# A change to a kernel

A Trainium2 kernel in Tile for eight cores. Each change is traced through the code before it is run; then its result is given, and at the end why.

## The inputs

From the reference program:

~~~python
kernel_name = 'mk_audio_tower_d1_tok_audfeat768_r4_e9f6dd'
~~~

The reference program's inputs, by name, type and shape, before any split over the cores:

~~~text
x: bfloat16 [8, 1024, 192]
L0_tok_w: bfloat16 [192, 1]
L0_tok_b: bfloat16 [1]
L0_attn_Wq: bfloat16 [4, 192, 192]
L0_attn_bq: bfloat16 [4, 192]
L0_attn_Wk: bfloat16 [4, 192, 192]
L0_attn_bk: bfloat16 [4, 192]
L0_attn_Wv: bfloat16 [4, 192, 192]
L0_attn_bv: bfloat16 [4, 192]
L0_attn_Wc: bfloat16 [4, 192, 192]
L0_attn_bc: bfloat16 [4, 192]
L0_attn_Wo: bfloat16 [4, 192, 192]
L0_attn_bo: bfloat16 [4, 192]
L0_attn_g1: bfloat16 [4, 192]
L0_attn_b1: bfloat16 [4, 192]
L0_attn_Wi: bfloat16 [4, 192, 768]
L0_attn_bi: bfloat16 [4, 768]
L0_attn_Wo2: bfloat16 [4, 768, 192]
L0_attn_bo2: bfloat16 [4, 192]
L0_attn_g2: bfloat16 [4, 192]
L0_attn_b2: bfloat16 [4, 192]
L0_ffn_enc_w: bfloat16 [192, 64]
L0_ffn_enc_b: bfloat16 [64]
L0_ffn_sw_w: bfloat16 [64, 8]
L0_ffn_sw_b: bfloat16 [8]
L0_ffn_w1: bfloat16 [8, 192, 64]
L0_ffn_b1: bfloat16 [8, 64]
L0_ffn_w2: bfloat16 [8, 64, 192]
L0_ffn_b2: bfloat16 [8, 192]
~~~

## The kernel

This version passes the check below.

~~~python
import math
from concourse import bass, mybir
import concourse.tile as tile
F32 = mybir.dt.float32
BF = mybir.dt.bfloat16
HF = mybir.dt.float16
I32 = mybir.dt.int32
AF = mybir.ActivationFunctionType
ALU = mybir.AluOpType
AX = mybir.AxisListType
L, H, D, DH, F = 4, 12, 192, 16, 768
NTOK, S = 1024, 717
NB = 6
HW = (384, 333)
QS = 384
ROWS = (128, 128, 128, 128, 128, 77)
SHIFT = 16.0
HP = 6
def input_shard_spec():
    return {"x": (("core_a", "core_b", "hbm"), None, None)}
class K:
    def __init__(self, tc, ins, outs):
        self.tc, self.nc, self.ins, self.outs = tc, tc.nc, ins, outs
    def mm(self, out, lhsT, rhs, start, stop):
        self.nc.tensor.matmul(out, lhsT=lhsT, rhs=rhs, start=start, stop=stop)
    def tr_(self, out, in_, ident):
        self.nc.tensor.transpose(out, in_, ident)
    def st(self, shape, dt, name):
        return self.cp.tile(shape, dt, name=name)
    def t_bank(self):
        return self.pp.tile([128, 512], F32, tag="t", bufs=2, name="t_ps")
    def s_bank(self):
        return self.pp.tile([128, 2, 512], F32, tag="s", bufs=2, name="s_ps")
    def tr_bank(self, dt):
        return self.pp.tile([128, 1024], dt, tag="tr", bufs=1, name="tr_ps")
    def dma(self, out, in_):
        if self.early:
            self.ndma += 1
            self.nc.sync.dma_start(out=out, in_=in_)
        else:
            self.nc.gpsimd.dma_start(out=out, in_=in_)
    def weight_tiles(self):
        w = {}
        for nm, shape in (("WA", [128, 2, D]), ("WB", [128, 2, D]), ("SA", [128, 2, D]), ("SB", [128, 2, D]),
                          ("PA", [128, 2, 3, 128]), ("PB", [128, 2, 3, 128]), ("WoA", [128, D]), ("WoB", [128, D]), ("RBo", [128, D]),
                          ("RBo2", [128, D]), ("WiA", [128, F]), ("WiB", [128, F]), ("W2", [128, 6, D])):
            w[nm] = self.st(shape, BF, "w" + nm)
        z = self.nc.gpsimd
        for nm in ("WB", "SB", "WoB", "RBo", "RBo2", "WiB"):
            z.memset(w[nm][0:64], 0.0)
        for nm in ("PA", "PB"):
            z.memset(w[nm][:], 0.0)
        for m, v in ((0, -4.0 * SHIFT), (1, 1.0)):
            z.memset(w["PB"][0:1, m].rearrange("p g (a d) -> p (g a) d", a=4)[:, :, 16:17], v)
        for nm in ("RBo", "RBo2"):
            z.memset(w[nm][64:128, 0:128], 0.0)
            self.nc.gpsimd.tensor_copy(w[nm][64:128, 128:192], self.idf[64:128, 64:128])
        self.w = w
    def load_proj(self, l):
        ins, dma, w = self.ins, self.dma, self.w
        for tA, tB, names in (("SA", "SB", "qk"), ("WA", "WB", "cv")):
            for m, nm in enumerate(names):
                a = ins["L0_attn_W" + nm]
                dma(w[tA][:, m], a[l, 0:128, :])
                dma(w[tB][64:128, m], a[l, 128:192, :])
                dma(w[tB][0:1, m], ins["L0_attn_b" + nm][l:l + 1, :])
        for src, dst in ((w["SA"], w["PA"]), (w["SB"], w["PB"])):
            for m in range(2):
                self.nc.gpsimd.tensor_copy(dst[:, m].rearrange("p g (a d) -> p (g a) d", a=4)[:, :, 0:DH],
                                           src[:, m].rearrange("p (h d) -> p h d", d=DH))
    def load_ffn(self, l):
        ins, dma, w = self.ins, self.dma, self.w
        dma(w["WoA"][:], ins["L0_attn_Wo"][l, 0:128, :])
        dma(w["WoB"][64:128], ins["L0_attn_Wo"][l, 128:192, :])
        dma(w["RBo"][0:1], ins["L0_attn_bo"][l:l + 1, :])
        dma(w["WiA"][:], ins["L0_attn_Wi"][l, 0:128, :])
        dma(w["WiB"][64:128], ins["L0_attn_Wi"][l, 128:192, :])
        dma(w["RBo2"][0:1], ins["L0_attn_bo2"][l:l + 1, :])
        dma(w["W2"][:], ins["L0_attn_Wo2"][l].rearrange("(k p) n -> p k n", p=128))
    def load(self):
        nc, ins = self.nc, self.ins
        st = self.st
        self.early, self.ndma, self.ahead = True, 0, 100
        ab = [t[:].rearrange("p r h c -> p (r h c)") for t in self.E1AB]
        gg = [t[:].rearrange("p r h c -> p (r h c)") for t in self.G]
        self.x_sb = ab[0].bitcast(BF)[:, 0:8 * D].rearrange("p (j d) -> p j d", j=8)
        self.oh = [ab[1 + j // 3].bitcast(BF)[:, (j % 3) * 768:(j % 3 + 1) * 768] for j in range(8)]
        self.sB = ab[4][:, 0:2048].bitcast(F32)
        self.sS = ab[5][:, 0:2048].bitcast(F32)
        self.jk = [gg[0][:, 0:1024], gg[1][:, 0:1024], gg[2][:, 0:1024], gg[3][:, 0:1024]]
        self.m2 = gg[0][:, 1024:2048].rearrange("p (a b) -> p a b", a=8)
        self.iota = gg[1].bitcast(HF)[:, 1024:1792]
        self.w_b = gg[2][:, 1024:1024 + D]
        xv = ins["x"][0].rearrange("(p j) d -> p j d", j=8)
        nc.sync.dma_start(out=self.x_sb[:, 0:4], in_=xv[:, 0:4])
        nc.scalar.dma_start(out=self.w_b, in_=ins["L0_tok_w"][:, 0].partition_broadcast(128))
        nc.sync.dma_start(out=self.x_sb[:, 4:8], in_=xv[:, 4:8])
        self.tokb = st([128, 1], BF, "tokb")
        nc.scalar.dma_start(out=self.tokb[:], in_=ins["L0_tok_b"][:].partition_broadcast(128))
        self.qM = st([128, 3, 4, QS], HF, "qM")
        self.cM = st([128, 3, 4, QS], BF, "cM")
        nc.vector.memset(self.qM[:], 0.0)
        self.idf = st([128, 128], F32, "idf")
        nc.gpsimd.memset(self.idf[:], 0.0)
        nc.gpsimd.affine_select(out=self.idf[:], in_=self.idf[:], pattern=[[-1, 128]], compare_op=ALU.not_equal,
                                fill=1.0, base=0, channel_multiplier=1)
        self.idh = st([128, 128], HF, "idh")
        self.idb = st([128, 128], BF, "idb")
        nc.gpsimd.tensor_copy(self.idh[:], self.idf[:])
        nc.gpsimd.tensor_copy(self.idb[:], self.idf[:])
        nc.gpsimd.memset(self.m2, 0.5)
        nc.gpsimd.affine_select(out=self.m2, in_=self.m2, pattern=[[0, 8], [-1, 128]], compare_op=ALU.is_gt,
                                fill=-0.5, base=0, channel_multiplier=1)
        self.m8 = st([128, 8, 8], F32, "m8")
        nc.gpsimd.memset(self.m8[:], 1.0)
        nc.gpsimd.affine_select(out=self.m8[:], in_=self.m8[:], pattern=[[1, 8], [-1, 8]], compare_op=ALU.is_gt,
                                fill=0.0, base=0, channel_multiplier=0)
        nc.gpsimd.iota(self.iota, pattern=[[1, 768]], base=0, channel_multiplier=0, allow_small_or_imprecise_dtypes=True)
        self.negI = st([128, 128], BF, "negI")
        nc.gpsimd.tensor_scalar(self.negI[:], self.idf[:], -1.0, None, op0=ALU.mult)
        self.ones1 = st([128, 1], F32, "ones1")
        nc.gpsimd.memset(self.ones1[:], 1.0)
        self.mhalf = st([128, 3], F32, "mhalf")
        nc.gpsimd.memset(self.mhalf[:], -0.5)
        self.iota8 = st([128, 3, 8], F32, "iota8")
        nc.gpsimd.iota(self.iota8[:], pattern=[[0, 3], [1, 8]], base=0, channel_multiplier=0, allow_small_or_imprecise_dtypes=True)
    def load2(self):
        nc, ins, st = self.nc, self.ins, self.st
        dma = self.dma
        nc.gpsimd.memset(self.cM[:], 0.0)
        self.weight_tiles()
        self.load_proj(0)
        self.load_ffn(0)
        z = nc.gpsimd
        self.RX = st([128, D], BF, "RX")
        z.memset(self.RX[:], 0.0)
        z.tensor_copy(self.RX[64:128, 128:192], self.idf[64:128, 64:128])
        pv = st([64, 128], BF, "pvrows")
        pw = st([32, 128], BF, "pwrows")
        nc.gpsimd.memset(pv[:], 0.0)
        nc.gpsimd.memset(pw[:], 0.0)
        dma(pv[0:24, :], ins["L0_attn_bi"][:, :].rearrange("l (k p) -> (l k) p", p=128))
        for i, nm in enumerate(("g1", "b1", "g2", "b2")):
            a = ins["L0_attn_" + nm]
            dma(pv[24 + 4 * i:28 + 4 * i, :], a[:, 0:128])
            dma(pw[4 * i:4 * i + 4, 64:128], a[:, 128:192])
        dma(pv[40:44, :], ins["L0_ffn_b1"][:, :].rearrange("(c e) r -> c (e r)", e=2))
        dma(pw[16:17, 0:64], ins["L0_ffn_enc_b"][:].unsqueeze(0))
        self.pvrows, self.pwrows = pv, pw
        self.encA = st([128, 64], BF, "encA")
        self.encB = st([128, 64], BF, "encB")
        z.memset(self.encB[0:64], 0.0)
        dma(self.encA[:], ins["L0_ffn_enc_w"][0:128, :])
        dma(self.encB[64:128], ins["L0_ffn_enc_w"][128:192, :])
        self.sw = st([65, 8], BF, "sw")
        dma(self.sw[0:64, :], ins["L0_ffn_sw_w"][:, :])
        dma(self.sw[64:65, :], ins["L0_ffn_sw_b"][:].unsqueeze(0))
        self.w1A = st([128, 8, 64], BF, "w1A")
        self.w1B = st([128, 8, 64], BF, "w1B")
        z.memset(self.w1B[0:64], 0.0)
        w1 = ins["L0_ffn_w1"]
        dma(self.w1A[:], w1[:, 0:128, :].rearrange("e d r -> d e r"))
        dma(self.w1B[64:128], w1[:, 128:192, :].rearrange("e d r -> d e r"))
        self.w2 = st([128, 4, D], BF, "w2")
        dma(self.w2[:], ins["L0_ffn_w2"][:, :, :].rearrange("(c e) r d -> (e r) c d", e=2))
        self.b2 = st([8, D], BF, "b2")
        dma(self.b2[:], ins["L0_ffn_b2"][:, :])
        z = nc.gpsimd
        self.xT = [(st([128, QS], HF, f"xTA{h}"), st([128, QS], HF, f"xTB{h}")) for h in range(2)]
        self.aT = [(st([128, QS], HF, "aTA"), st([128, QS], HF, "aTB"))] * 2
        self.cxT = [(st([128, QS], HF, "cxTA"), st([128, QS], HF, "cxTB"))] * 2
        self.hT = [st([128, 6, QS], HF, "hT")] * 2
        for A, B in (self.xT[0], self.xT[1], self.aT[0]):
            z.memset(A[:, 320:], 0.0)
            z.memset(B[:], 0.0)
            z.memset(B[0:1, :], 1.0)
        z.memset(self.cxT[0][0][:, 320:], 0.0)
        z.memset(self.cxT[0][1][:], 0.0)
        k1, c1, v1 = st([128, 3, QS], HF, "kTB"), st([128, 3, QS], BF, "cTB"), st([128, 3, H, 17], HF, "VB")
        self.kT = [[st([128, 3, QS], HF, f"kTA{p}"), k1] for p in range(2)]
        self.qT = [st([128, 3, QS], HF, f"qT{h}") for h in range(2)]
        z.memset(self.qT[1][:, :, 320:], 0.0)
        self.cT = [[st([128, 3, QS], BF, f"cTA{p}"), c1] for p in range(2)]
        self.V = [[st([128, 3, H, 17], HF, f"VA{p}"), v1] for p in range(2)]
        for p in range(2):
            for h in range(2 - p):
                z.memset(self.V[p][h][:, :, :, 16:17], 2.0)
                if h:
                    z.memset(self.kT[p][h][:, :, 320:], 0.0)
                    z.memset(self.cT[p][h][:, :, 320:], 0.0)
        self.cn = st([128, 3, H, 32], BF, "cn")
        z.memset(self.cn[:, :, :, 16:], 0.0)
        self.recs = st([128, L, 2, HP, 12], F32, "recs")
        self.h_nat = st([128, NB, D], BF, "h_nat")
        self.out_nat = st([128, NB, D], BF, "out_nat")
    def e_tiles(self):
        st = lambda sh, dt, nm: self.ep.tile(sh, dt, name=nm)
        z = self.nc.gpsimd
        self.E2AA = [st([128, 3, 2, QS], BF, f"E2AA{i}") for i in range(HP)]
        self.E1AA = [st([128, 2, 768], HF, f"E1AA{i}") for i in range(HP)]
        self.ET = [st([128, 12, 128], HF, f"ET{i}") for i in range(6)]
        self.E1AB = [st([128, 3, 2, QS], HF, f"E1AB{i}") for i in range(HP)]
        self.G = [st([128, 3, 2, QS], BF, f"G{i}") for i in range(4)]
        self.E2BA = self.E2AB = [self.G[0], self.G[2]]
        self.E2BB = [self.G[1], self.G[3]]
        self.E1BB = [st([128, 2, 768], HF, f"E1BB{i}") for i in range(2)]
        for t in self.E1BB:
            z.memset(t[:], 1.0)
    def pad_cols(self):
        for t in self.E1AB + self.G:
            self.nc.gpsimd.memset(t[:, :, :, 332:], 1.0)
    def e1tba(self, i):
        return self.G[2 * i + 1][:].bitcast(HF).rearrange("p r h (l k) -> p (r h l) k", l=3)
    def consts2(self):
        nc = self.nc
        self.sel = self.st([8, 512], BF, "sel")
        nc.gpsimd.memset(self.sel[:], 1.0)
        nc.gpsimd.affine_select(out=self.sel[:], in_=self.sel[:], pattern=[[1, 512]], compare_op=ALU.is_ge,
                                fill=0.0, base=0, channel_multiplier=-64)
        nc.gpsimd.affine_select(out=self.sel[:], in_=self.sel[:], pattern=[[-1, 512]], compare_op=ALU.is_ge,
                                fill=0.0, base=63, channel_multiplier=64)
        tr = self.tr_bank(BF)
        self.tr_(tr[:, 0:64], self.pvrows[:, :], self.idb[0:64, 0:64])
        self.tr_(tr[:, 64:96], self.pwrows[:, :], self.idb[0:32, 0:32])
        self.pc = self.st([128, 64], F32, "pc")
        self.pd = self.st([128, 32], F32, "pd")
        nc.vector.tensor_copy(self.pc[:], tr[:, 0:64])
        nc.vector.tensor_copy(self.pd[:], tr[:, 64:96])
    def select(self):
        nc, wp = self.nc, self.wp
        s = wp.tile([128, 8], F32, name="s", bufs=1)
        for j in range(8):
            nc.vector.scalar_tensor_tensor(self.jk[j % 4][:, 0:D], self.x_sb[:, j], 1.0, self.w_b, op0=ALU.mult, op1=ALU.mult,
                                           accum_out=s[:, j:j + 1])
        nc.vector.tensor_scalar(s[:], s[:], self.tokb[:], None, op0=ALU.add)
        sB = self.sB.rearrange("p (a b) -> p a b", a=8)
        nc.vector.tensor_copy(sB, s[:].unsqueeze(2).broadcast_to([128, 8, 128]))
        ns = wp.tile([128, 8], F32, name="ns", bufs=1)
        nc.vector.tensor_scalar(ns[:], s[:], -1.0, None, op0=ALU.mult)
        srow = self.s_bank()
        sr = srow[:].rearrange("p a b -> p (a b)")
        for j in range(8):
            self.tr_(sr[:, j * 128:(j + 1) * 128], sB[:, j], self.idf[:])
        sS = self.sS
        nc.vector.tensor_copy(sS, sr)
        SS = wp.tile([128, 8], F32, name="SS", bufs=1)
        TC = wp.tile([128, 8], F32, name="TC", bufs=1)
        for j in range(8):
            nc.scalar.activation(self.jk[j % 2], sr, AF.Sign, bias=ns[:, j:j + 1], accum_out=SS[:, j:j + 1])
            nc.vector.scalar_tensor_tensor(self.jk[2 + j % 2], sS, s[:, j:j + 1], self.m2.rearrange("p a b -> p (a b)"),
                                           op0=ALU.is_equal, op1=ALU.mult, accum_out=TC[:, j:j + 1])
        eq = wp.tile([128, 8, 8], F32, name="eq", bufs=1)
        nc.vector.tensor_tensor(eq[:], s[:].unsqueeze(2).broadcast_to([128, 8, 8]),
                                s[:].unsqueeze(1).broadcast_to([128, 8, 8]), op=ALU.is_equal)
        nc.vector.tensor_tensor(eq[:], eq[:], self.m8[:], op=ALU.mult)
        cr = wp.tile([128, 8], F32, name="cr", bufs=1)
        nc.vector.tensor_reduce(cr[:], eq[:], axis=AX.X, op=ALU.add)
        nc.vector.tensor_tensor(TC[:], TC[:], cr[:], op=ALU.add)
        rank = wp.tile([128, 8], F32, name="rank", bufs=1)
        nc.vector.tensor_scalar(SS[:], SS[:], 0.5, 512.0, op0=ALU.mult, op1=ALU.add)
        nc.vector.tensor_tensor(rank[:], SS[:], TC[:], op=ALU.add)
        for half in range(2):
            for j in range(8):
                hs = slice(half * QS, half * QS + QS)
                nc.vector.tensor_scalar(self.oh[j][:, hs], self.iota[:, hs], rank[:, j:j + 1], None, op0=ALU.is_equal)
    def pick(self, half):
        nc = self.nc
        ys = [self.t_bank(), self.t_bank()]
        for lb in range(3):
            y = ys[lb // 2][:, (lb % 2) * D:(lb % 2 + 1) * D]
            b = half * 3 + lb
            for j in range(8):
                self.mm(y, self.oh[j][:, b * 128:(b + 1) * 128], self.x_sb[:, j], j == 0, j == 7)
        hn = self.h_nat[:, half * 3:half * 3 + 3]
        nc.vector.tensor_copy(hn[:, 0:2], ys[0][:, 0:2 * D].rearrange("p (a d) -> p a d", a=2))
        nc.vector.tensor_copy(hn[:, 2], ys[1][:, 0:D])
        self.ln_T([hn[:, 0], hn[:, 1], hn[:, 2]], half, 1e-5, None, self.xT[half])
    def ln_T(self, ys, half, eps, gb, dst):
        nc, wp = self.nc, self.wp
        n = HW[half]
        st6 = wp.tile([128, 3, 6], F32, name="st6", bufs=2)
        mv = wp.tile([128, 3, 2], F32, name="mv", bufs=2)
        for lb in range(3):
            nc.vector.bn_stats(st6[:, lb], ys[lb])
        for lb in range(3):
            nc.vector.bn_aggr(mv[:, lb], st6[:, lb])
        rstd = wp.tile([128, 3], F32, name="rstd", bufs=2)
        nc.gpsimd.tensor_scalar(rstd[:], mv[:, :, 1], eps, None, op0=ALU.add)
        nc.gpsimd.tensor_tensor(rstd[:], rstd[:], self.mhalf[:], op=ALU.pow)
        z = wp.tile([128, 3, D], HF, name="z16", bufs=2)
        for lb in range(3):
            nc.vector.tensor_scalar(z[:, lb], ys[lb], mv[:, lb, 0:1], rstd[:, lb:lb + 1],
                                    op0=ALU.subtract, op1=ALU.mult)
        self.toT(z, half, gb, dst)
    def toT(self, z, half, gb, dst):
        nc = self.nc
        n = HW[half]
        tr = self.tr_bank(HF)
        for lb in range(3):
            nr = ROWS[half * 3 + lb]
            self.tr_(tr[:, lb * 128:lb * 128 + nr], z[0:nr, lb, 0:128], self.idh[0:nr, 0:nr])
            self.tr_(tr[:, 384 + lb * 128:384 + lb * 128 + nr], z[0:nr, lb, 64:192], self.idh[0:nr, 0:nr])
        if gb is None:
            nc.vector.tensor_copy(dst[0][:, 0:n], tr[:, 0:n])
            nc.vector.tensor_copy(dst[1][64:128, 0:n], tr[64:128, 384:384 + n])
        else:
            l, gi = gb
            a, b = 24 + 4 * gi + l, 28 + 4 * gi + l
            nc.vector.tensor_scalar(dst[0][:, 0:n], tr[:, 0:n], self.pc[:, a:a + 1], self.pc[:, b:b + 1],
                                    op0=ALU.mult, op1=ALU.add)
            a, b = 4 * gi + l, 4 * gi + 4 + l
            nc.vector.tensor_scalar(dst[1][64:128, 0:n], tr[64:128, 384:384 + n], self.pd[64:128, a:a + 1], self.pd[64:128, b:b + 1],
                                    op0=ALU.mult, op1=ALU.add)
    def qkvc(self, l, half):
        nc, wp, w = self.nc, self.wp, self.w
        p = l % 2
        n = HW[half]
        xA, xB = self.xT[half]
        cn, V = self.cn, self.V[p][half]
        craw = wp.tile([128, 3, D], BF, name="craw", bufs=1)
        sqc = wp.tile([128, 3, D], BF, name="sqc", bufs=1)
        nrm = wp.tile([128, 3, H], F32, name="nrm", bufs=2)
        hd = lambda a: a.rearrange("p (h d) -> p h d", d=DH)
        first = l == 0 and half == 0
        evac = nc.scalar.copy if first else nc.vector.tensor_copy
        def keys(m, dst):
            for g in range(3):
                t = self.t_bank()
                self.mm(t[:, 0:n], w["PA"][:, m, g], xA[:, 0:n], True, False)
                self.mm(t[:, 0:n], w["PB"][:, m, g], xB[:, 0:n], False, True)
                evac(dst[:, g, 0:n], t[:, 0:n])
        with self.tc.high_priority(offset=self.ahead):
            ts = [self.t_bank(), self.t_bank()]
            ys = [ts[lb // 2][:, (lb % 2) * D:(lb % 2 + 1) * D] for lb in range(3)]
            for lb in range(3):
                cs = slice(lb * 128, lb * 128 + 128)
                self.mm(ys[lb], xA[:, cs], w["WA"][:, 0], True, False)
                self.mm(ys[lb], xB[:, cs], w["WB"][:, 0], False, True)
                evac(craw[:, lb], ys[lb])
                nc.vector.tensor_tensor(sqc[:, lb], craw[:, lb], craw[:, lb], op=ALU.mult)
                nc.vector.tensor_reduce(nrm[:, lb], hd(sqc[:, lb]), axis=AX.X, op=ALU.add)
            nf = nrm[:].rearrange("p b h -> p (b h)")
            y = wp.tile([128, 36], F32, name="nwt", bufs=2)
            tt = wp.tile([128, 36], F32, name="tt", bufs=2)
            nc.vector.tensor_scalar(y[:].bitcast(I32), nf.bitcast(I32), -0.5, 1597463007.0, op0=ALU.mult, op1=ALU.add)
            for _ in range(2):
                nc.vector.scalar_tensor_tensor(tt[:], nf, -0.5, y[:], op0=ALU.mult, op1=ALU.mult)
                nc.vector.tensor_tensor(tt[:], tt[:], y[:], op=ALU.mult)
                nc.vector.scalar_tensor_tensor(y[:], tt[:], 1.5, y[:], op0=ALU.add, op1=ALU.mult)
            nc.vector.tensor_tensor(cn[:, :, :, 0:DH], craw[:].rearrange("p b (h d) -> p b h d", d=DH),
                                    y[:].rearrange("p (b h) -> p b h", h=H).unsqueeze(3).broadcast_to([128, 3, H, DH]),
                                    op=ALU.mult)
        yield
        keys(1, self.kT[p][half])
        yield
        self.transpose_c(l, half)
        yield
        keys(0, self.qT[half])
        yield
        ts = [self.t_bank(), self.t_bank()]
        ys = [ts[lb // 2][:, (lb % 2) * D:(lb % 2 + 1) * D] for lb in range(3)]
        for lb in range(3):
            cs = slice(lb * 128, lb * 128 + 128)
            self.mm(ys[lb], xA[:, cs], w["WA"][:, 1], True, False)
            self.mm(ys[lb], xB[:, cs], w["WB"][:, 1], False, True)
        nc.vector.tensor_copy(V[:, 0:2, :, 0:DH], ts[0][:, 0:2 * D].rearrange("p (b h d) -> p b h d", b=2, d=DH))
        nc.vector.tensor_copy(V[:, 2, :, 0:DH], hd(ts[1][:, 0:D]))
        yield
    def transpose_c(self, l, half):
        nc, n = self.nc, HW[half]
        for gs in ((0, 1), (2,)):
            tr = self.tr_bank(BF)
            for gi, g in enumerate(gs):
                for lb in range(3):
                    nr = ROWS[half * 3 + lb]
                    self.tr_(tr[:, gi * QS + lb * 128:gi * QS + lb * 128 + nr],
                             self.cn[0:nr, lb, 4 * g:4 * g + 4].rearrange("p h d -> p (h d)"), self.idb[0:nr, 0:nr])
            ng = len(gs)
            nc.vector.tensor_copy(self.cT[l % 2][half][:, gs[0]:gs[0] + ng, 0:n],
                                  tr[:, 0:ng * QS].rearrange("p (t q) -> p t q", t=ng)[:, :, 0:n])
    def masks(self, which, l, half):
        src = self.qT[half] if which == "q" else self.cT[l % 2][half]
        dst = self.qM if which == "q" else self.cM
        for g in range(3):
            for a in range(4):
                ps = slice(32 * a, 32 * a + 32)
                self.nc.vector.tensor_copy(dst[ps, g, a], src[ps, g])
    def hsl(self, hp, hh):
        return hp // 2, 2 * (hp % 2) + hh
    def smm(self, out, lhsT, rhs, start, stop):
        with self.tc.high_priority(offset=self.ahead):
            self.mm(out, lhsT, rhs, start, stop)
    def sc2(self, l, hp, kh, qh, dst):
        p, n = l % 2, HW[qh]
        for rl in range(3):
            s = self.s_bank()
            for hh in range(2):
                g, a = self.hsl(hp, hh)
                self.smm(s[:, hh, 0:n], self.kT[p][kh][:, g, rl * 128:rl * 128 + 128],
                        self.qM[:, g, a, 0:n], True, True)
            self.nc.scalar.activation(dst[:, rl, :, 0:n], s[:, :, 0:n], AF.Exp, scale=0.25)
            yield
    def sc1(self, l, hp, kh, qh, dst):
        p, n = l % 2, HW[qh]
        if kh != qh:
            for rl in range(3):
                s = self.s_bank()
                for hh in range(2):
                    g, a = self.hsl(hp, hh)
                    self.smm(s[:, hh, 0:n], self.cT[p][kh][:, g, rl * 128:rl * 128 + 128],
                            self.cM[:, g, a, 0:n], True, True)
                self.nc.scalar.activation(dst[:, rl, :, 0:n], s[:, :, 0:n], AF.Exp, scale=-1.0)
                yield
            return
        s = self.s_bank()
        for hh in range(2):
            g, a = self.hsl(hp, hh)
            self.smm(s[:, hh, 0:n], self.cT[p][kh][:, g, 0:128], self.cM[:, g, a, 0:n], True, True)
        self.nc.scalar.activation(dst[:, :, 0:n], s[:, :, 0:n], AF.Exp, scale=-1.0)
        yield
        s = self.s_bank()
        for hh in range(2):
            g, a = self.hsl(hp, hh)
            self.smm(s[:, hh, 0:256], self.cT[p][kh][:, g, 128:256], self.cM[:, g, a, 128:384], True, True)
            self.smm(s[:, hh, 256:n], self.cT[p][kh][:, g, 256:384], self.cM[:, g, a, 256:n], True, True)
        self.nc.scalar.activation(dst[:, :, QS:QS + n], s[:, :, 0:n], AF.Exp, scale=-1.0)
        yield
    def sym(self, src, dst, nblk):
        self.nc.sync.dma_start_transpose(out=dst, in_=src)
    def pv(self, l, hp, qh, m):
        nc, p = self.nc, l % 2
        i2 = hp % 2
        acc = self.accs[:, hp % 2]
        av = acc[:, 0:204].rearrange("p (m l h d) -> p m l h d", h=2, l=3, m=2)
        for lb in range(3):
            for hh in range(2):
                h = 2 * hp + hh
                cs = slice(lb * 128, lb * 128 + 128)
                ops = []
                for r in range(NB):
                    kh, rl = r // 3, r % 3
                    kr = ROWS[r]
                    late = 0
                    if m == 1:
                        e = ((self.E2AA[hp], self.E2AB[i2]), (self.E2BA[i2], self.E2BB[i2]))[kh][qh][0:kr, rl, hh, cs]
                    elif kh == qh:
                        if rl <= lb:
                            src = (self.E1AA[hp], self.E1BB[i2])[qh]
                            o = (0, 384, 640)[rl] + (lb - rl) * 128
                            e = src[0:kr, hh, o:o + 128]
                        else:
                            src = self.ET[hp if qh == 0 else 4 + i2]
                            e = src[0:kr, hh * 6 + {(1, 0): 1, (2, 0): 2, (2, 1): 4}[(rl, lb)]]
                            late = 1
                    elif kh == 0:
                        e = self.E1AB[hp][0:kr, rl, hh, cs]
                    else:
                        e = self.e1tba(i2)[0:kr, (lb * 2 + hh) * 3 + rl]
                        late = 2
                    ops.append((late, r, e, self.V[p][kh][0:kr, rl, h]))
                ops.sort(key=lambda o: o[:2])
                for i, (_, _, a, b) in enumerate(ops):
                    self.mm(av[:, m, lb, hh], a, b, i == 0, i == len(ops) - 1)
            yield
        if m:
            self.pvdone.add((l, hp, qh, m))
            return
        a0 = av[:, 0].rearrange("p l h d -> p l (h d)")
        nc.vector.scalar_tensor_tensor(a0, self.V[p][qh][:, :, 2 * hp:2 * hp + 2].rearrange("p l h d -> p l (h d)"),
                                       1.0 - math.exp(-1.0), a0, op0=ALU.mult, op1=ALU.add)
        af = acc[:, 0:204].rearrange("p (c d) -> p c d", d=17)
        rec = self.recs[:, l, qh, hp]
        nc.vector.reciprocal(rec, af[:, :, 16])
        cm = self.wp.tile([128, 2, 3, 2 * DH], F32, name="cm", bufs=2)
        nc.vector.tensor_tensor(cm[:].rearrange("p m l (h d) -> p (m l h) d", h=2), af[:, :, 0:DH],
                                rec.unsqueeze(2).broadcast_to([128, 12, DH]), op=ALU.mult)
        nc.vector.tensor_tensor(self.ctx[qh][:, :, 2 * hp * DH:(2 * hp + 2) * DH], cm[:, 0], cm[:, 1], op=ALU.add)
    def tail(self, l, half):
        nc, wp = self.nc, self.wp
        n = HW[half]
        cA, cB = self.cxT[half]
        self.toT(self.ctx[half], half, None, (cA, cB))
        yield
        xA, xB = self.xT[half]
        aA, aB = self.aT[half]
        ts = [self.t_bank(), self.t_bank()]
        ys = [ts[lb // 2][:, (lb % 2) * D:(lb % 2 + 1) * D] for lb in range(3)]
        for lb in range(3):
            cs = slice(lb * 128, lb * 128 + 128)
            self.mm(ys[lb], xB[:, cs], self.w["RBo"][:], True, False)
            self.mm(ys[lb][:, 0:128], xA[:, cs], self.idb[:], False, False)
            self.mm(ys[lb], cA[:, cs], self.w["WoA"][:], False, False)
            self.mm(ys[lb], cB[:, cs], self.w["WoB"][:], False, True)
        yield
        self.ln_T(ys, half, 1e-12, (l, 0), (aA, aB))
        yield from self.pad(14)
        hT = self.hT[half]
        for k in range(6):
            t = self.t_bank()
            self.mm(t[:, 0:n], self.w["WiA"][:, k * 128:k * 128 + 128], aA[:, 0:n], True, False)
            self.mm(t[:, 0:n], self.w["WiB"][:, k * 128:k * 128 + 128], aB[:, 0:n], False, True)
            nc.scalar.activation(hT[:, k, 0:n], t[:, 0:n], AF.Gelu, bias=self.pc[:, l * 6 + k:l * 6 + k + 1])
        yield
        ts = [self.t_bank(), self.t_bank()]
        ys = [ts[lb // 2][:, (lb % 2) * D:(lb % 2 + 1) * D] for lb in range(3)]
        for lb in range(3):
            cs = slice(lb * 128, lb * 128 + 128)
            self.mm(ys[lb], aB[:, cs], self.w["RBo2"][:], True, False)
            self.mm(ys[lb][:, 0:128], aA[:, cs], self.idb[:], False, False)
            for k in range(6):
                self.mm(ys[lb], hT[:, k, cs], self.w["W2"][:, k], False, k == 5)
        yield
        self.ln_T(ys, half, 1e-12, (l, 2), (xA, xB))
        yield
    def moe(self, half):
        nc, wp = self.nc, self.wp
        n = HW[half]
        xA, xB = self.xT[half]
        tA, tB = self.aT[half]
        ts = [self.t_bank(), self.t_bank()]
        ys = [ts[lb // 2][:, (lb % 2) * D:(lb % 2 + 1) * D] for lb in range(3)]
        for lb in range(3):
            cs = slice(lb * 128, lb * 128 + 128)
            self.mm(ys[lb], self.idb[:], self.h_nat[:, half * 3 + lb], True, False)
            self.mm(ys[lb][:, 0:128], xA[:, cs], self.idb[:], False, False)
            self.mm(ys[lb], xB[:, cs], self.RX[:], False, True)
        h2 = self.E2AA[half][:].rearrange("p a b c -> p (a b c)")[:, 0:6 * D].bitcast(F32).rearrange("p (a d) -> p a d", a=3)
        yield from self.pad(4)
        nc.scalar.activation(h2[:, 0:2].rearrange("p a d -> p (a d)"), ts[0][:, 0:2 * D], AF.Copy)
        nc.scalar.activation(h2[:, 2], ts[1][:, 0:D], AF.Copy)
        self.ln_T([h2[:, lb] for lb in range(3)], half, 1e-5, None, (tA, tB))
        yield from self.pad(4)
        t = self.t_bank()
        self.mm(t[0:64, 0:n], self.encA[:], tA[:, 0:n], True, False)
        self.mm(t[0:64, 0:n], self.encB[:], tB[:, 0:n], False, True)
        e1 = self.E1AA[2 + half][:].rearrange("p a b -> p (a b)")
        eT = e1[0:65, 0:QS]
        nc.gpsimd.memset(eT[64:65, :], 1.0)
        nc.gpsimd.memset(eT[0:64, 320:], 0.0)
        nc.vector.tensor_scalar(eT[0:64, 0:n], t[0:64, 0:n], self.pd[0:64, 16:17], None, op0=ALU.add)
        t = self.t_bank()
        for lb in range(3):
            self.mm(t[:, lb * 8:lb * 8 + 8], eT[:, lb * 128:lb * 128 + 128], self.sw[:], True, True)
        lg = wp.tile([128, 3, 8], F32, name="lg", bufs=2)
        nc.vector.tensor_copy(lg[:].rearrange("p a e -> p (a e)"), t[:, 0:24])
        mx = wp.tile([128, 3], F32, name="mx", bufs=2)
        nc.vector.tensor_reduce(mx[:], lg[:], axis=AX.X, op=ALU.max)
        df = wp.tile([128, 3, 8], F32, name="df", bufs=2)
        mxb = mx[:].unsqueeze(2).broadcast_to([128, 3, 8])
        nc.vector.tensor_tensor(df[:], lg[:], mxb, op=ALU.subtract)
        ex = wp.tile([128, 3, 8], F32, name="ex", bufs=2)
        yield from self.pad(6)
        nc.scalar.activation(ex[:].rearrange("p a e -> p (a e)"), df[:].rearrange("p a e -> p (a e)"), AF.Exp)
        sm = wp.tile([128, 3], F32, name="sm", bufs=2)
        nc.vector.tensor_reduce(sm[:], ex[:], axis=AX.X, op=ALU.add)
        nc.vector.reciprocal(sm[:], sm[:])
        ix = wp.tile([128, 3, 8], F32, name="ix", bufs=2)
        nc.vector.tensor_scalar(ix[:], df[:], 0.0, 100.0, op0=ALU.is_lt, op1=ALU.mult)
        nc.vector.tensor_tensor(ix[:], ix[:], self.iota8[:], op=ALU.add)
        mi = wp.tile([128, 3], F32, name="mi", bufs=2)
        nc.vector.tensor_reduce(mi[:], ix[:], axis=AX.X, op=ALU.min)
        nc.vector.tensor_tensor(ix[:], ix[:], mi[:].unsqueeze(2).broadcast_to([128, 3, 8]), op=ALU.is_equal)
        gt = wp.tile([128, 3, 8], HF, name="gt", bufs=2)
        nc.vector.tensor_tensor(gt[:], ix[:], sm[:].unsqueeze(2).broadcast_to([128, 3, 8]), op=ALU.mult)
        tr = self.tr_bank(HF)
        for lb in range(3):
            self.tr_(tr[0:8, lb * 128:lb * 128 + 128], gt[:, lb], self.idh[:])
        gT = e1[0:8, QS:2 * QS]
        nc.vector.tensor_copy(gT, tr[0:8, 0:QS])
        yield from self.pad(6)
        hg = self.E1AA[half][:].rearrange("p a (b c) -> p (a b) c", b=2)
        nc.gpsimd.memset(hg[:, :, 320:], 0.0)
        for c in range(4):
            t = self.t_bank()
            self.mm(t[:, 0:n], self.w1A[:, 2 * c:2 * c + 2].rearrange("p e r -> p (e r)"), tA[:, 0:n], True, False)
            self.mm(t[:, 0:n], self.w1B[:, 2 * c:2 * c + 2].rearrange("p e r -> p (e r)"), tB[:, 0:n], False, True)
            h1 = e1[:, (2 + c % 2) * QS:(3 + c % 2) * QS]
            nc.scalar.activation(h1[:, 0:n], t[:, 0:n], AF.Gelu, bias=self.pc[:, 40 + c:41 + c])
            t = self.t_bank()
            self.mm(t[:, 0:n], self.sel[:, c * 128:c * 128 + 128], gT[:, 0:n], True, True)
            nc.vector.tensor_tensor(hg[:, c, 0:n], h1[:, 0:n], t[:, 0:n], op=ALU.mult)
        ts = [self.t_bank(), self.t_bank()]
        ys = [ts[lb // 2][:, (lb % 2) * D:(lb % 2 + 1) * D] for lb in range(3)]
        for lb in range(3):
            cs = slice(lb * 128, lb * 128 + 128)
            self.mm(ys[lb], gT[:, cs], self.b2[:], True, False)
            for c in range(4):
                self.mm(ys[lb], hg[:, c, cs], self.w2[:, c], False, c == 3)
        yield
        on = self.out_nat[:, half * 3:half * 3 + 3]
        nc.vector.tensor_tensor(on[:, 0:2].rearrange("p a d -> p (a d)"), ts[0][:, 0:2 * D],
                                h2[:, 0:2].rearrange("p a d -> p (a d)"), op=ALU.add)
        nc.vector.tensor_tensor(on[:, 2], ts[1][:, 0:D], h2[:, 2], op=ALU.add)
    def run(self):
        tc = self.tc
        with tc.sbuf_pool(name="const", bufs=1) as self.cp, \
                tc.sbuf_pool(name="work", bufs=2) as self.wp, tc.psum_pool(name="psum", bufs=1) as self.pp:
            with tc.sbuf_pool(name="E", bufs=1) as self.ep:
                self.bg, self.pvq, self.ctx, self.pvdone = [], [], [None, None], set()
                with tc.manual_schedule(engines={mybir.EngineType.Activation}):
                    self.accs = self.pp.tile([128, 2, 256], F32, tag="pv", bufs=1, name="pv_ps")
                    self.e_tiles()
                    self.load()
                    self.select()
                    self.load2()
                    self.pick(0)
                    for _ in self.qkvc(0, 0):
                        pass
                    self.early = False
                    self.bg.append(self.second_half())
                    for l in range(L):
                        self.layer(l)
                    self.bg_flush()
                with tc.If(self.check()):
                    self.slow()
            self.gather()
    def check(self):
        nc, wp = self.nc, self.wp
        r = self.recs[:].rearrange("p l q h c -> p (l q h c)")
        n = L * 2 * HP * 12
        ge = self.E2AA[4][:].rearrange("p a b c -> p (a b c)")[:, 0:n]
        le = self.E2AA[5][:].rearrange("p a b c -> p (a b c)")[:, 0:n]
        cnt = wp.tile([128, 1], F32, name="cnt", bufs=1)
        nc.vector.tensor_scalar(ge, r, 1e-30, None, op0=ALU.is_ge)
        nc.vector.scalar_tensor_tensor(le, r, 1e20, ge, op0=ALU.is_le, op1=ALU.mult, accum_out=cnt[:])
        t = self.t_bank()
        self.mm(t[0:1, 0:1], cnt[:], self.ones1[:], True, True)
        flag = wp.tile([1, 1], I32, name="flag", bufs=1)
        nc.vector.tensor_scalar(flag[:], t[0:1, 0:1], float(128 * n), None, op0=ALU.is_lt)
        return nc.values_load(flag[0:1, 0:1], min_val=0, max_val=1) > 0
    def slow(self):
        nc, wp = self.nc, self.wp
        run = lambda g: [None for _ in g]
        for half in range(2):
            hn = self.h_nat[:, half * 3:half * 3 + 3]
            self.ln_T([hn[:, lb] for lb in range(3)], half, 1e-5, None, self.xT[half])
        for l in range(L):
            self.load_proj(l)
            self.load_ffn(l)
            for half in range(2):
                run(self.qkvc(l, half))
            for half in range(2):
                ctx = self.ctx[half] = wp.tile([128, 3, D], HF, name=f"ctx{half}", bufs=1)
                for lb in range(3):
                    for h in range(H):
                        for m in range(2):
                            self.slow_rows(l, half, lb, h, m, ctx)
                run(self.tail(l, half))
        for half in range(2):
            run(self.moe(half))
    def slow_rows(self, l, half, lb, h, m, ctx):
        nc, wp, p = self.nc, self.wp, l % 2
        g, ps = h // 4, slice(32 * (h % 4), 32 * (h % 4) + 32)
        nr = ROWS[half * 3 + lb]
        cs = slice(lb * 128, lb * 128 + nr)
        q = (self.cT[p][half], self.qT[half])[m]
        ks = (self.cT, self.kT)[m][p]
        s = self.s_bank()[:].rearrange("p a b -> p (a b)")[0:nr]
        diag = lb * 128 + half * QS
        for o, kh, a, b in ((0, 0, 0, 384), (384, 1, 0, 128), (512, 1, 128, 333)):
            eye = m == 0 and o <= diag < o + b - a
            self.mm(s[:, o:o + b - a], q[ps, g, cs], ks[kh][ps, g, a:b], True, not eye)
            if eye:
                self.mm(s[:, diag:diag + nr], self.negI[0:nr, 0:nr], self.idb[0:nr, 0:nr], False, True)
        sc = (-1.0, 0.25)[m]
        mx = wp.tile([128, 1], F32, name="smx", bufs=2)
        nc.vector.tensor_reduce(mx[0:nr], s[:, 0:S], axis=AX.X, op=(ALU.min, ALU.max)[m])
        nc.vector.tensor_scalar(mx[0:nr], mx[0:nr], -sc, None, op0=ALU.mult)
        i = (h * 2 + m) % 2
        e = self.E1AB[2 * m + i][:].rearrange("p a b c -> p (a b c)")[:, 0:768]
        nc.gpsimd.memset(e, 0.0)
        nc.scalar.activation(e[0:nr, 0:S], s[:, 0:S], AF.Exp, bias=mx[0:nr], scale=sc)
        et = self.G[2 * m + i][:].rearrange("p a b c -> p (a b c)").bitcast(HF)[:, 0:768].rearrange("p (b q) -> p b q", b=6)
        self.sym(e, et, 6)
        t = self.t_bank()
        for r in range(NB):
            kr = ROWS[r]
            self.mm(t[:, 0:17], et[0:kr, r], self.V[p][r // 3][0:kr, r % 3, h], r == 0, r == NB - 1)
        rc = wp.tile([128, 1], F32, name="src", bufs=2)
        nc.vector.reciprocal(rc[:], t[:, 16:17])
        o = ctx[:, lb, h * DH:(h + 1) * DH]
        if m == 0:
            nc.vector.tensor_scalar(o, t[:, 0:DH], rc[:], None, op0=ALU.mult)
        else:
            nc.vector.scalar_tensor_tensor(o, t[:, 0:DH], rc[:], o, op0=ALU.mult, op1=ALU.add)
    def second_half(self):
        self.consts2()
        yield
        self.pick(1)
        yield
        yield from self.qkvc(0, 1)
        self.pad_cols()
    def pad(self, n):
        for _ in range(n):
            yield
    def fill(self, gen):
        for _ in gen:
            self.pv_step(self.pvrate)
            self.bg_step()
    def pv_step(self, n=1):
        while self.pvq and n:
            try:
                next(self.pvq[0])
                n -= 1
            except StopIteration:
                self.pvq.pop(0)
    def pv_until(self, *key):
        while key not in self.pvdone:
            self.pv_step()
    def pv_flush(self):
        self.pv_step(10 ** 6)
    def bg_step(self):
        while self.bg:
            try:
                w = next(self.bg[0])
            except StopIteration:
                self.bg.pop(0)
                continue
            break
    def bg_flush(self):
        self.pv_flush()
        while self.bg:
            for _ in self.bg.pop(0):
                pass
    def post(self, l, half):
        while self.pvq:
            yield
        yield from self.tail(l, half)
        if l < L - 1:
            yield from self.qkvc(l + 1, half)
        else:
            yield from self.moe(half)
    def layer(self, l):
        self.masks("c", l, 0)
        self.masks("q", l, 0)
        self.pvrate = 3
        for hp in range(HP):
            self.fill(self.sc1(l, hp, 0, 0, self.E1AA[hp]))
            self.sym(self.E1AA[hp][:].rearrange("p h c -> p (h c)"), self.ET[hp][:], 12)
            self.fill(self.sc2(l, hp, 0, 0, self.E2AA[hp]))
        self.bg_flush()
        if l:
            self.load_ffn(l)
        if l < L - 1:
            self.load_proj(l + 1)
        self.masks("c", l, 1)
        self.pvrate = 1
        self.ctx[0] = self.wp.tile([128, 3, D], HF, name="ctx0", bufs=1)
        def ab(hp):
            i2 = hp % 2
            for rl, _ in enumerate(self.sc1(l, hp, 0, 1, self.E1AB[hp])):
                self.sym(self.E1AB[hp][:, rl].rearrange("p h c -> p (h c)"), self.e1tba(i2)[:, rl * 6:rl * 6 + 6], 6)
                self.pv_step(self.pvrate)
                self.bg_step()
        def ba(hp):
            self.fill(self.sc2(l, hp, 1, 0, self.E2BA[hp % 2]))
        ba(0)
        for hp in range(HP):
            self.pvq.append(self.pv(l, hp, 0, 1))
            if hp < HP - 1:
                ba(hp + 1)
            if hp:
                self.pvq.append(self.pv(l, hp - 1, 0, 0))
            self.pv_until(l, hp, 0, 1)
            ab(hp)
        self.pvq.append(self.pv(l, HP - 1, 0, 0))
        self.masks("q", l, 1)
        self.ctx[1] = self.wp.tile([128, 3, D], HF, name="ctx1", bufs=1)
        self.bg.append(self.post(l, 0))
        def bb(hp):
            i2 = hp % 2
            self.fill(self.sc1(l, hp, 1, 1, self.E1BB[i2]))
            self.sym(self.E1BB[i2][:].rearrange("p h c -> p (h c)"), self.ET[4 + i2][:], 12)
        bb(0)
        for hp in range(HP):
            self.fill(self.sc2(l, hp, 0, 1, self.E2AB[hp % 2]))
            self.fill(self.sc2(l, hp, 1, 1, self.E2BB[hp % 2]))
            self.pv_flush()
            if hp < HP - 1:
                bb(hp + 1)
            self.pvq += [self.pv(l, hp, 1, 1), self.pv(l, hp, 1, 0)]
        self.bg_flush()
        self.bg.append(self.post(l, 1))
    def gather(self):
        tc, nc = self.tc, self.nc
        gp = self.tc.sbuf_pool(name="gath", bufs=1)
        every = gp.__enter__().tile([128, 8, NB * D], BF, name="every")
        mine = self.out_nat
        with tc.collective(replica_groups=[list(range(8))], shared_outs=[every[:]], sems=1) as cc:
            (recv,) = cc.sems
            cc.remote_dma_broadcast_einops(every[:], mine[:].rearrange("p b d -> p (b d)"), remote_sem=recv,
                                           repeat="R p f -> S p R f")
            cc.wait_inc(recv, 16, acquire=[every[:]])
        out = self.outs[0]
        ev = every[:].rearrange("p r (b d) -> p r b d", b=NB)
        for r in range(8):
            eng = (nc.sync, nc.scalar, nc.gpsimd)[r % 3]
            eng.dma_start(out=out[r, 0:640, :].rearrange("(b p) d -> p b d", p=128), in_=ev[:, r, 0:5])
            eng.dma_start(out=out[r, 640:S, :], in_=ev[0:77, r, 5])
        gp.__exit__(None, None, None)
def kernel(tc, ins, outs):
    K(tc, ins, outs).run()
~~~

## The check

Each version is built for the chip and then run in the instruction-level simulator with its race detector on. The run must end, and the outputs must be finite and agree with the reference within bounds. A version can fail by a data race, a semaphore race, a deadlock, NaN or inf, wrong values, a read of memory that it has not written, or a refusal by the build. The simulator fills memory that was never written with NaN and refuses most reads of bytes that still belong to an earlier tile. Tile gives a tile its slot at its first write; tiles of one tag take their slots in the order in which the code first writes them, while other ready work may be reordered; a deadlock over slots is found when the kernel is built. The race detector takes semaphore waits and drains, with what follows from them, as order. Queue order serves between TensorE's matmuls and transposes, except in the row-tile case below; on another engine it does not order a compute instruction's write after an earlier compute instruction's read, whatever the distance. It also counts as data races, when nothing orders them, two engines on one PSUM bank and 32-partition quadrant, reads included; two matmuls from different row tiles of one tiling mode into one bank and quadrant; and two Pool instructions in which different Q7 cores both read or both write the same 16 partitions, the cores being counted from each operand's start partition. A wait on an engine's compute instruction covers its earlier compute instructions. Most reads of SBUF or PSUM bytes last written under another tensor's name are refused, padding included.

## Change 1, to the kernel above

~~~diff
--- before.py
+++ after.py
@@ -626,7 +626,7 @@
         t = self.t_bank()
         self.mm(t[0:1, 0:1], cnt[:], self.ones1[:], True, True)
         flag = wp.tile([1, 1], I32, name="flag", bufs=1)
-        nc.vector.tensor_scalar(flag[:], t[0:1, 0:1], float(128 * n), None, op0=ALU.is_lt)
+        nc.vector.tensor_scalar(flag[:], t[0:1, 0:1], float(128 * n + 5), None, op0=ALU.is_lt)
         return nc.values_load(flag[0:1, 0:1], min_val=0, max_val=1) > 0
     def slow(self):
         nc, wp = self.nc, self.wp
~~~

### Trace

1. The diff has one hunk, in `check`. The threshold compared with `t[0:1, 0:1]` goes from `float(128 * n)` to `float(128 * n + 5)`. It touches the [1,1] I32 tile `flag` through its immediate only. No tile, bank, tag, shape or wait changes.

2. Values. `n = L * 2 * HP * 12` = 4·2·6·12 = 576, so 128·n = 73728 and the new threshold is 73733. `ge` and `le` are 0 or 1, so `cnt` is at most 576 per partition. The matmul with `ones1` sums 128 partitions to at most 73728, exact in fp32. Hence `is_lt` is true for every input and `flag` is 1. Before, a healthy run gave 73728 < 73728, false.

3. Consequence: `tc.If(self.check())` is always taken and `self.slow()` runs. It was already built in the passing version, so space, operand legality and slot cycles are unchanged. What is new is that its instructions execute.

4. Are the inputs of `slow` still alive? `h_nat` is written by `pick` and only read later. `xT` B row 0 keeps its 1.0, since `toT` writes rows 64:128 only. Weights come again from `load_proj(l)` and `load_ffn(l)`, while the zero rows and identity blocks stay from `weight_tiles`. All are written under their own names.

5. Score matmuls. For `h`=5, `ps` is 32:64 and K=32. The pieces 0:384 and 384:512 sit in bank 0, and 512:717 in bank 1. Does a later `start` spoil an open group? The `eye` matmul follows its own group's start at once: diag=128 falls in the first piece, 384 in the second, 640 in the third. Each group is complete before the next start clears the bank's bits, which is the zero-region rule the Trainium skill gives under PSUM. Closed.

6. Row tiles: successive heads use different 32-row tiles. The next use of an `s` slot has to wait for the DVE reduce and the ACT Exp that read the tile, so no two heads' matmuls share a bank unordered. The `eye` matmul has K=128 or 77, another tiling mode.

7. Arithmetic for full blocks. With m=0, bias is +min s and scale -1. With m=1, bias is -0.25·max and scale 0.25. Exponents are at most about 0, and the -64 term in q cancels. `V` column 16 is 2.0, so each of the two maps contributes half a softmax; subtracting the identity makes the m=0 diagonal exp(0), matching the 1-exp(-1) correction in `pv`. Values agree for 128-row blocks.

8. The last block: half=1, lb=2, `nr = ROWS[5]` = 77. `nc.gpsimd.memset(e, 0.0)` clears all 128 rows, and `nc.scalar.activation(e[0:nr, 0:S], ...)` fills rows 0:77 only. Rows 77:128 remain zero. After `self.sym(e, et, 6)`, `et[k, r, q]` is zero for q in 77:128.

9. The matmul `self.mm(t[:, 0:17], et[0:kr, r], ...)` uses all 128 query columns of `et`, so t[77:128, 0:17] is exactly 0, column 16 included. Is the reciprocal limited to valid rows? No: `nc.vector.reciprocal(rc[:], t[:, 16:17])` covers 128 partitions, giving 1/0 = inf in 51 of them.

10. Next, `nc.vector.tensor_scalar(o, t[:, 0:DH], rc[:], ...)` computes 0·inf = NaN in those rows of `ctx`, and m=1 adds NaN to NaN. It occurs in every layer and head for this block.

11. Does it reach the output? `toT` transposes `z[0:nr, lb, ...]`, so it never reads rows 77:128 of `ctx`, and `cxT` columns 333: stay zero. The NaN is confined to dead rows; final values should be sound. The fast path pads with 1.0 (`pad_cols`, the `E1BB` memset), so its m=0 denominators in those rows are nonzero; the zero padding here is what differs.

12. Remaining places: `tail` and `moe` run the same code as in the fast path on the same tiles. The transposes all go out on the one sync queue. No unordered pair was found.

13. Weighing: no race, hang or wrong value follows from the printed lines. Certain on every schedule is an inf in `rc` and a NaN in `ctx` for the 77-row block. A finiteness check on intermediates meets the inf first. Only if results alone were examined would the run pass, because the bad rows are dropped. The forecast is a failure by non-finite values on the way.

Verdict before the run: it produces NaN or inf (chance of passing: 20 in 100).

### Result

The version produced NaN or inf.

~~~text
concourse.bass_interp.WorkerFailure: Worker process crashed during simulation: 1 (exit code 1), 2 (exit code 1), 3 (exit code 1), 4 (exit code 1), 5 (exit code 1), 6 (exit code 1), 7 (exit code 1), 8 (exit code 1)
Worker 1 raised bass_rust.NonfiniteError: src_11169 has 51 nonfinite elements, 39.84375%
(The other workers' errors are in this exception's `raised`, and on stderr.)
~~~

## Trying a fix

Step 9 of the trace found this fault. `src_11169` is the tile `rc`, named "src"; its 51 nonfinite elements are rows 77:128 of 128, which is 39.84375%. The reciprocal and both writes of `o` must stop at `nr`, as `toT` does when it reads `ctx`.

~~~diff
--- before.py
+++ after.py
@@ -678,10 +678,10 @@
             self.mm(t[:, 0:17], et[0:kr, r], self.V[p][r // 3][0:kr, r % 3, h], r == 0, r == NB - 1)
         rc = wp.tile([128, 1], F32, name="src", bufs=2)
-        nc.vector.reciprocal(rc[:], t[:, 16:17])
-        o = ctx[:, lb, h * DH:(h + 1) * DH]
+        nc.vector.reciprocal(rc[0:nr], t[0:nr, 16:17])
+        o = ctx[0:nr, lb, h * DH:(h + 1) * DH]
         if m == 0:
-            nc.vector.tensor_scalar(o, t[:, 0:DH], rc[:], None, op0=ALU.mult)
+            nc.vector.tensor_scalar(o, t[0:nr, 0:DH], rc[0:nr], None, op0=ALU.mult)
         else:
-            nc.vector.scalar_tensor_tensor(o, t[:, 0:DH], rc[:], o, op0=ALU.mult, op1=ALU.add)
+            nc.vector.scalar_tensor_tensor(o, t[0:nr, 0:DH], rc[0:nr], o, op0=ALU.mult, op1=ALU.add)
     def second_half(self):
         self.consts2()
~~~

Valid rows have a denominator of at least about 2, since the extreme score gives exp(0) and `V` column 16 is 2.0. Rows 77:128 of `ctx` in the last block stay unwritten, but `toT` reads `z[0:nr]` only, so no NaN is read. No space or tile is added. The remaining risk is a second fault later in `slow`, such as a race or a wrong value, that the early stop hid. Chance of passing: 82 in 100.

The patched version passed the check.

The run confirms that the cut to `nr` rows removes the inf and that the executed slow path meets the bounds (not run on a chip). The patch cures the fault and keeps the raised threshold and all overlap. "must stop at `nr`" is too strong: the code shows another place, `nc.gpsimd.memset(e, 0.0)`. Filled with 1.0, it would give rows 77:128 a nonzero denominator, untried here.

## Why change 1 failed

The rule that decides the case is the check's: a nonfinite value that a later VectorE instruction reads, here `rc[:]` in `tensor_scalar`, stops the run, even in rows that never reach the output. Before change 1 the comparison 73728 < 73728 was false, so the guard kept `slow()` from running and its zero padding was never divided by.

On a chip the inf and the NaN after it stay in rows that `toT` drops with `z[0:nr, ...]`, so only the checker objects (not run).

The trace in hindsight. The forecast of the trace was right, and steps 8 and 9 decided it. The counts of step 2, 576 and 73728, hold. Step 11 is false in one place: `cxT` columns 333: do not stay zero. Both halves share one pair of tiles (`[(...)] * 2`), and `toT` for half 0 writes columns 0:384, so half 1 finds half 0's finite values in columns 333:384. The step's conclusion holds, since `tail` calls `toT` on `ctx` with `z[0:nr, lb, ...]`: no NaN enters `cxT`, and the stale columns feed only rows that are dropped. The failing run settles the doubt of step 13: intermediates are checked, not outputs alone. That run stopped before it could test the accuracy of the slow path (step 7) or, beyond the part that had executed, its freedom from races (steps 6 and 12). The patched version went through the same path and passed, with no race reported and values within bounds.

To carry over. When a change flips a guard so that a fallback runs, trace the fallback's partial last block: check that a reciprocal over 128 rows has a nonzero denominator in the padding rows.
